# A change to a kernel

A Trainium2 kernel in raw Bass. Each change is traced through the code before it is run; then its result is given, and at the end why.

## The inputs

From the reference program:

~~~python
kernel_name = 'mk_prb_d1_jaxref_r4_5be171'
~~~

The reference program's inputs, by name, type and shape:

~~~text
L0_attn_x: float32 [8, 512, 256]
L0_attn_WQ: float32 [256, 256]
L0_attn_WK: float32 [256, 256]
L0_attn_WV: float32 [256, 256]
L0_attn_WO: float32 [256, 256]
L0_ffn_Wq: float32 [16, 256, 64]
L0_ffn_Wk: float32 [16, 256, 64]
L0_ffn_Wv: float32 [16, 8, 256, 64]
L0_ffn_Wo: float32 [16, 8, 64, 256]
L0_ffn_Wsel_v: float32 [16, 8, 256]
L0_ffn_Wsel_o: float32 [16, 8, 256]
L0_ffn_ln1_g: float32 [256]
L0_ffn_ln1_b: float32 [256]
L0_ffn_ln2_g: float32 [256]
L0_ffn_ln2_b: float32 [256]
L0_ffn_W1: float32 [256, 1024]
L0_ffn_b1: float32 [1024]
L0_ffn_W2: float32 [1024, 256]
L0_ffn_b2: float32 [256]
~~~

## The kernel

This version passes the check below. Parts that the changes do not touch are left out, as marked.

~~~python
from contextlib import ExitStack
import concourse.bass as bass
from concourse import mybir
B, S, D = 8, 512, 256
H = 16
CA = D // H
P, E = 64, 8
F = 1024
NROT = 32
HALF = NROT // 2
EPS = 1e-5
NP = 128
TT = S // NP
KC = D // NP
FC = F // NP
HP = H // 2
NQK = 4 * P
NA = 6 * CA
NPROJ = NQK + NA
EP = E // 2
G2 = 2 * E
STK = 6 * CA
BIG = 1e30
SIG_ONE = 17.4
UNITS = 16
HALF_U = 9
FILL = {9: [("pva", 0, 0), ("g", 0, 0), ("g", 0, 1)], 10: [("proj", 0, 0), ("proj", 0, 1)],
        11: [("o", 0, 0), ("proj", 0, 2)], 12: [("g", 0, 2), ("proj", 0, 3)], 13: [("o", 0, 1), ("g", 0, 3)],
        14: [("v", 1, 2), ("o", 0, 2)], 15: [("v", 1, 3), ("o", 0, 3)],
        0: [("v", 0, 1)], 1: [("v", 0, 2)], 2: [("g", 1, 2), ("o", 1, 1)], 3: [("g", 1, 3), ("o", 1, 2)],
        4: [("v", 0, 3)], 5: [("o", 1, 3)], 6: [("v", 1, 0)], 7: [("v", 1, 1)], 8: [("gt", 0, 0), ("pvb", 0, 0)]}
FRONT = [("gt", 1, 0), ("pvb", 1, 0), ("pva", 1, 0), ("g", 1, 0), ("g", 1, 1), ("v", 0, 0), ("o", 1, 0)]
FIRST, INNER, TAIL = range(3)
def of_last(job, u):
    if u is not None and u >= HALF_U:
        return job[0] != "proj"
    return job[0] in ("gt", "pvb", "pva", "g", "o") and job[1] == 1
ORDER = ([(j, of_last(j, u)) for u in range(HALF_U, UNITS) for j in FILL[u]] + [(j, of_last(j, None)) for j in FRONT]
         + [(j, of_last(j, u)) for u in range(HALF_U) for j in FILL[u]])
JOBS = [(j, last) for j, last in ORDER if j[0] != "o"]
NJ = len(JOBS)
LATE = [j for j, last in JOBS if last]
EARLY = [j for j, last in JOBS if not last]
START, NEXT, END = range(3)
XB = 4
X_START = [("xnT", 0), ("xnT", 1), ("gate", 0), ("gate", 1)]
X_OUT = [("aT", 0), ("aT", 1), ("wo", 0), ("wo", 1)]
X_JOBS = {START: X_START,
# ... lines 49 to 51 left out
NX = len(X_JOBS[NEXT])
PRIME = 6
def unit(u):
    return u // 8, (u % 8) // 2, u % 2 == 1
def place(kind, job):
    if kind == FIRST:
        return EARLY.index(job)
    if kind == TAIL:
        return HP * NJ - len(LATE) + LATE.index(job)
    return [j for j, _ in JOBS].index(job) - len(LATE)
def place_done(kind, job):
    if job[1] == 1:
        return place(kind, job)
    return (HP * NJ if kind == TAIL else 0) + [j for j, _ in JOBS].index(job) - len(LATE) - NJ
def x_place(kind, job):
    return X_JOBS[kind].index(job) - (XB if kind == START else 0)
def beside(kind, u):
    jobs = FRONT if u is None else FILL[u]
    return [j for j in jobs if kind == INNER or of_last(j, u) == (kind == TAIL)]
def build(nc, x, wqk, wv, wo, wsel, w_out, w1, w2, b1, rows, ident, ident_h, mask, sel, rope, rank, out):
    f32, bf16 = mybir.dt.float32, mybir.dt.bfloat16
    f32r = mybir.dt.float32r
    ALU, ACT, AX = mybir.AluOpType, mybir.ActivationFunctionType, mybir.AxisListType
    x_v = x.rearrange("b (t p) d -> b p t d", p=NP)
    out_v = out.rearrange("b (t p) d -> b p t d", p=NP)
    with ExitStack() as ctx:
        def sb(name, shape, dt=f32):
            return ctx.enter_context(nc.sbuf_tensor(name, shape, dt))
        def sem(name):
            return ctx.enter_context(nc.semaphore(name))
# ... lines 82 to 97 left out
        zero_hb = sb("zero_hb", [NP, S], bf16)
# ... lines 99 to 102 left out
        wo_sb = sb("wo_sb", [NP, 2 * EP, D])
# ... lines 104 to 107 left out
        xnT_l = sb("xnT_l", [NP, KC, S], f32r)
        stats = sb("stats", [NP, TT, 6])
        mv = sb("mv", [NP, TT, 2])
        var = sb("var", [NP, TT])
        root = sb("root", [NP, TT])
        rstd = sb("rstd", [NP, TT])
        logit = sb("logit", [NP, TT, 2 * H * E])
        sig = sb("sig", [NP, TT, 2 * H * E])
        gate = sb("gate", [NP, TT, 2 * H * E])
        pick = sb("pick", [NP, TT, 2 * H * E])
        best = sb("best", [NP, TT, 2 * H])
        hT = sb("hT", [NP, FC, S])
        a_sb = sb("a_sb", [NP, TT, D])
        acc = sb("acc", [NP, TT, D])
        resid = sb("resid", [NP, TT, D])
        fin = sb("fin", [NP, TT, D])
        raw = sb("raw", [NP, TT, NPROJ])
        rot = sb("rot", [NP, 4, TT, 4, HALF])
        q_s = sb("q_s", [NP, 2, S], f32r)
        k_h = sb("k_h", [NP, 2, S], f32r)
# ... lines 128 to 138 left out
        rden = sb("rden", [NP, 2, 2, TT])
        probs = sb("probs", [NP, 2, S])
        v_hl = sb("v_hl", [NP, TT, 2, 2 * P], f32r)
        ptb_h = sb("ptb_h", [NP, TT, S], f32r)
        ptb_l = sb("ptb_l", [NP, TT, S], f32r)
        o_low = sb("o_low", [P, S])
        pta = hT[:, 0:TT, :]
        gs = sb("gs", [NP, 2, 3, TT, E])
        gpart = sb("gpart", [NP, 2, TT, 3, E], bf16)
        gT = sb("gT", [NP, S], bf16)
        oT = sb("oT", [NP, S])
        u_sb = sb("u_sb", [NP, 2, S])
        va = sb("va", [NP, TT, 2 * CA])
        s1 = rot[:].rearrange("q a t g c -> q (a t g c)").rearrange("q (t d) -> q t d", t=TT)
        s1T = probs
        aT = vm
        bank = [ctx.enter_context(nc.psum_tensor(f"bank{i}", [NP, S], f32)) for i in range(8)]
        ybank = [bank[0], bank[1]]
# ... lines 157 to 164 left out
        wo_in = [sem("wo_in0"), sem("wo_in1")]
        out_stored = sem("out_stored")
# ... lines 167 to 173 left out
        y_free = sem("y_free")
        s1_ready = sem("s1_ready")
        resid_ready = sem("resid_ready")
        batch_done = sem("batch_done")
        w_full = sem("w_full")
        w_free = [sem("w_free0"), sem("w_free1")]
        rope_ready = sem("rope_ready")
        va_ready = sem("va_ready")
        stack_ready = sem("stack_ready")
        v_ready = sem("v_ready")
# ... lines 184 to 186 left out
        t_full = sem("t_full")
        t_free = [sem("t_free_expert"), sem("t_free_causal")]
        t_high = sem("t_high")
        o_half = sem("o_half")
        qk_full, qk_high, qk_low = sem("qk_full"), sem("qk_high"), sem("qk_low")
        stack_full, stack_out = sem("stack_full"), sem("stack_out")
        wv_split = [sem("wv_split0"), sem("wv_split1")]
        xnT_high = sem("xnT_high")
        xnT_split = sem("xnT_split")
        v_split = sem("v_split")
        gpart_ready = sem("gpart_ready")
        o_done = sem("o_done")
        dve_step = sem("dve_step")
        batch_step = sem("batch_step")
        pool_step = sem("pool_step")
        block = ctx.enter_context(nc.Block())
        @block.sync
        def _(sp):
            for dst, src in ((ident_sb[:], ident), (ident_hb[:], ident_h), (mask_sb[:], mask), (sel_sb[:], sel),
                             (rope_sb[:], rope), (rank_sb[:], rank), (b1_sb[:], b1), (rows_sb[:], rows),
                             (wsel_sb[:], wsel), (w_out_sb[:], w_out), (w1_sb[:], w1), (w2_sb[:], w2)):
                sp.dma_start(dst, src).then_inc(consts_in, 16)
            def load_x(b):
                sp.dma_start(x_sb[:], x_v[bass.ds(b, 1), :, :, :].rearrange("b p t d -> p (b t) d")).then_inc(x_in, 16)
            def load_pair(b, p):
                it = b * HP + p
                sp.wait_ge(rope_ready, it + PRIME)
                sp.dma_start(wqk_sb[:], wqk[bass.ds(p, 1), :, :, :].rearrange("o q k n -> (o q) k n")).then_inc(wqk_in, 16)
                for j in range(2):
                    sp.wait_ge(wv_split[j], it + PRIME)
                    sp.dma_start(wv_sb[:, :, j * E * P:(j + 1) * E * P], wv[bass.ds(p, 1), :, :, j * E * P:(j + 1) * E * P].rearrange("o q k n -> (o q) k n")).then_inc(wv_in[j], 16)
                for j in range(2):
                    sp.wait_ge(o_done, it * (2 * EP) + (j - 1) * EP + PRIME)
                    sp.dma_start(wo_sb[:, j * EP:(j + 1) * EP, :], wo[bass.ds(p, 1), :, j * EP:(j + 1) * EP, :].rearrange("o q k n -> (o q) k n")).then_inc(wo_in[j], 16)
            def store(b):
                sp.wait_ge(batch_done, b + 1 + PRIME)
                sp.dma_start(out_v[bass.ds(b, 1), :, :, :].rearrange("b p t d -> p (b t) d"), fin[:]).then_inc(out_stored, 16)
            load_x(0)
            with sp.Fori(0, HP) as p:
                load_pair(0, p)
            with sp.Fori(1, B) as b:
                sp.wait_ge(resid_ready, b + PRIME)
                load_x(b)
                load_pair(b, 0)
                store(b - 1)
                with sp.Fori(1, HP) as p:
                    load_pair(b, p)
            store(B - 1)
            sp.wait_ge(out_stored, B * 16 + PRIME)
        @block.gpsimd
        def _(pool):
            nc.gpsimd.memset(zero_hb[:], 0.0).then_inc(zeroed, 1)
            nc.gpsimd.memset(first_pool[:], 0.0).then_inc(zeroed, 1)
            for i, s in enumerate(wv_split):
                nc.gpsimd.memset(primer[:, i:i + 1], 0.0).then_inc(s, PRIME)
            nc.gpsimd.memset(gT[:], 0.0).then_inc(zeroed, 1)
            with pool.Fori(0, B) as b:
                def w_read(kind, b, p, job):
                    at = place(kind, job)
                    pool.wait_ge(w_free[at % 2], b * (HP * NJ // 2) + p * (NJ // 2) + at // 2 + 1 + PRIME)
                def pair(b, p, kind):
                    it = b * HP + p
                    last_it = it - 1 if kind == INNER else b * HP + (HP - 1)
                    n = 0
                    STEPS = 8
                    def made(ins):
                        nonlocal n
                        n += 1
                        ins.then_inc(pool_step, 1)
                        pool.wait_ge(pool_step, (last_it + 1 if kind != FIRST else it) * STEPS - (kind != FIRST) + n)
                    def split_wv(j):
                        cols = slice(j * E * P, (j + 1) * E * P)
                        pool.wait_ge(wv_in[j], it * 16 + 16)
                        pool.wait_ge(v_ready, it * (2 * TT) + (j - 1) * TT + PRIME)
                        made(nc.gpsimd.tensor_tensor(wv_h[:, :, cols], wv_sb[:, :, cols], zero_hb[:, None, :].to_broadcast([NP, KC, E * P]), ALU.add))
                        nc.gpsimd.tensor_tensor(wv_l[:, :, cols], wv_sb[:, :, cols], wv_h.bitcast(f32)[:, :, cols], ALU.subtract).then_inc(wv_split[j], 1)
                    def split_v(j, of):
                        pool.wait_ge(v_ready, of * (2 * TT) + TT * j + TT + PRIME)
                        made(nc.gpsimd.tensor_tensor(v_hl[:, :, j, 0:P], v_sb[:, :, j, :], zero_hb[:, 0:TT * P].rearrange("q (t c) -> q t c", t=TT), ALU.add))
                        nc.gpsimd.tensor_tensor(v_hl[:, :, j, P:2 * P], v_sb[:, :, j, :], v_hl.bitcast(f32)[:, :, j, 0:P], ALU.subtract).then_inc(v_split, 1)
                    if kind == TAIL:
                        split_v(1, last_it)
                        return
# ... lines 270 to 287 left out
                    nc.gpsimd.tensor_copy(sk[:, :, 3:5, :], pk[:, :, 0:2, :])
                    nc.gpsimd.tensor_copy(sk[:, :, 5, :], pk[:, :, 0, :]).then_inc(stack_ready, 1)
                    if kind == INNER:
                        split_v(1, last_it)
                    split_wv(1)
                    if kind == INNER:
                        w_read(kind, b, p, ("pva", 1, 0))
                    nc.gpsimd.tensor_tensor(va[:], raw[:, :, NQK + 4 * CA:], zero_hb[:, 0:TT * 2 * CA].rearrange("q (t c) -> q t c", t=TT), ALU.add).then_inc(va_ready, 1)
                    split_v(0, it)
                    assert n == STEPS - (kind == FIRST), n
                for k in range(KC):
                    at = x_place(START, ("xnT", k))
                    pool.wait_ge(x_free[at % XB], b * (NX // XB) + 1 + at // XB + 1 + PRIME)
                    nc.gpsimd.tensor_tensor(xnT_h[:, k, :], xnT[:, k, :], zero_hb[:], ALU.add).then_inc(xnT_high, 1)
                    pool.wait_ge(xnT_high, b * KC + k + 1)
                    nc.gpsimd.tensor_tensor(xnT_l[:, k, :], xnT[:, k, :], xnT_h.bitcast(f32)[:, k, :], ALU.subtract).then_inc(xnT_split, 1)
                pair(b, 0, FIRST)
                with pool.Fori(1, HP) as p:
# ... lines 306 to 308 left out
        def _(pe):
            pe.wait_ge(consts_in, 12 * 16)
            pe.wait_ge(zeroed, 3)
            for i, s in enumerate((w_full, o_done, t_full)):
                nc.tensor.matmul(bank[7][:, 16 * i:16 * i + 16], zero_hb[:, 0:NP], zero_hb[:, 0:16], start=True, stop=True).then_inc(s, PRIME)
            def three(out, chunks):
                n = 0
                for lh, ll, rh, rl in chunks:
                    for lhs, rhs in ((lh, rh), (lh, rl), (ll, rh)):
                        n += 1
                        last = nc.tensor.matmul(out, lhs, rhs, start=n == 1, stop=n == 3 * len(chunks))
                return last
            def x_bank(b, kind, job):
                at = x_place(kind, job)
                pe.wait_ge(x_free[at % XB], b * (NX // XB) + 1 + at // XB + PRIME)
                return xbank[at % XB]
            def x_read(b, kind, name):
                for i in range(2):
                    at = x_place(kind, (name, i))
                    pe.wait_ge(x_free[at % XB], b * (NX // XB) + 1 + at // XB + 1 + PRIME)
            def turn_rows(b, kind, name, src):
                for k in range(KC):
                    o = x_bank(b, kind, (name, k))
                    for t in range(TT):
                        mm = nc.tensor.transpose(o[:, t * NP:(t + 1) * NP], src[:, t, k * NP:(k + 1) * NP], ident_sb[:])
                    mm.then_inc(x_full, 1)
            def rows_of(b, kind, name, lhs, w, chunks):
                for i in range(TT // 2):
                    o = x_bank(b, kind, (name, i))
                    for t in (2 * i, 2 * i + 1):
                        for k in range(chunks):
                            mm = nc.tensor.matmul(o[:, (t % 2) * D:(t % 2 + 1) * D], lhs[:, k, t * NP:(t + 1) * NP], w[:, k, :], start=k == 0, stop=k == chunks - 1)
                    mm.then_inc(x_full, 1)
            def hidden(b, kind, f):
                o = x_bank(b, kind, ("f1", f))
                for k in range(KC):
                    mm = nc.tensor.matmul(o[:], w1_sb[:, k, f * NP:(f + 1) * NP], s1T[:, k, :], start=k == 0, stop=k == KC - 1)
                mm.then_inc(x_full, 1)
            def clear_sums(b):
                pe.wait_ge(y_free, b * 2 + PRIME)
                for y in ybank:
                    nc.tensor.matmul(y[:], zero_hb[:, 0:NP], zero_hb[:], start=True, stop=True, skip_group_check=True)
            def causal_out(b):
                pe.wait_ge(exp_done, b * (HP * UNITS) + HP * UNITS + PRIME)
                for free in t_free:
                    pe.wait_ge(free, b * (HP * UNITS // 2) + HP * UNITS // 2 + PRIME)
                at = place(TAIL, ("pva", 1, 0))
                pe.wait_ge(w_free[at % 2], b * (HP * NJ // 2) + at // 2 + 1 + PRIME)
                turn_rows(b, NEXT, "aT", a_sb)
                x_read(b, NEXT, "aT")
                rows_of(b, NEXT, "wo", aT, w_out_sb, KC)
            def norm_turned(b, kind, of):
                pe.wait_ge(xn_ready, of + 1)
                turn_rows(b, kind, "xnT", xn)
            def gate_logits(b, kind):
                x_read(b, kind, "xnT")
                rows_of(b, kind, "gate", xnT, wsel_sb, KC)
# ... lines 366 to 379 left out
            def pair(b, p, kind):
                it = b * HP + p
                last_it = it - 1 if kind == INNER else b * HP + (HP - 1)
                def w_bank(job):
                    at = place(kind, job)
                    pe.wait_ge(w_free[at % 2], b * (HP * NJ // 2) + p * (NJ // 2) + at // 2 + PRIME)
                    return wbank[at % 2]
                def w_read(job):
                    at = place(kind, job)
                    pe.wait_ge(w_free[at % 2], b * (HP * NJ // 2) + p * (NJ // 2) + at // 2 + 1 + PRIME)
                def project_in(t):
                    if t == 0:
                        pe.wait_ge(wqk_in, it * 16 + 16)
                    o = w_bank(("proj", 0, t))
                    for k in range(KC):
                        mm = nc.tensor.matmul(o[:, 0:NPROJ], xnT[:, k, t * NP:(t + 1) * NP], wqk_sb[:, k, :], start=k == 0, stop=k == KC - 1)
                    mm.then_inc(w_full, 1)
                def values(j, t, of):
                    o = w_bank(("v", j, t))
                    if t == 0:
                        pe.wait_ge(wv_split[j], of + 1 + PRIME)
                        pe.wait_ge(xnT_split, b * KC + KC)
                    cols = slice(j * E * P, (j + 1) * E * P)
                    three(o[:], [(xnT_h[:, k, t * NP:(t + 1) * NP], xnT_l[:, k, t * NP:(t + 1) * NP],
                                  wv_h[:, k, cols], wv_l[:, k, cols]) for k in range(KC)]).then_inc(w_full, 1)
                def scores(u, of):
                    j, qt, causal = unit(u)
                    pe.wait_ge(exp_done, of * UNITS + u - 1 + PRIME)
                    o = sbank[u % 2]
                    qs = slice(qt * NP, (qt + 1) * NP)
                    if causal:
                        nc.tensor.matmul(o[:, 0:(qt + 1) * NP], stackT[:, j, qs], stackT[:, 2 + j, 0:(qt + 1) * NP], start=True, stop=False)
                        mm = nc.tensor.matmul(o[:, qs], ident_hb[:], mask_sb[:], start=False, stop=True)
                    else:
                        nc.tensor.matmul(o[:], q_s[:, j, qs], k_h[:, j, :], start=True, stop=False)
                        mm = nc.tensor.matmul(o[:], q_s[:, j, qs], k_l[:, j, :], start=False, stop=True)
                    mm.then_inc(s_full, 1)
                def turn(u, of):
                    j, qt, causal = unit(u)
                    pe.wait_ge(t_free[u % 2], of * (UNITS // 2) + u // 2 + PRIME)
                    pe.wait_ge(exp_done, of * UNITS + u + 1 + PRIME)
                    for c in range(qt + 1 if causal else TT):
                        mm = nc.tensor.transpose(tbank[u % 2][:, c * NP:(c + 1) * NP], probs[:, u % 2, c * NP:(c + 1) * NP], ident_sb[:])
                    mm.then_inc(t_full, 1)
                def gate_rows(j, of):
                    o = w_bank(("gt", j, 0))
                    pe.wait_ge(gpart_ready, of * 2 + j + 1)
                    for t in range(TT):
                        mm = nc.tensor.transpose(o.bitcast(bf16)[0:3 * E, t * NP:(t + 1) * NP], gpart[:, j, t].rearrange("q s e -> q (s e)"), ident_hb[:])
                    mm.then_inc(w_full, 1)
                def attend(j, of):
                    o = w_bank(("pvb", j, 0))
                    pe.wait_ge(v_split, of * 2 + j + 1)
                    pe.wait_ge(t_free[0], of * (UNITS // 2) + TT * j + TT + PRIME)
                    for k in range(TT):
                        nc.tensor.matmul(o[:], v_hl[:, k, j, :], ptb_h[:, k, :], start=k == 0, stop=False)
                        mm = nc.tensor.matmul(o[:], v_hl[:, k, j, :], ptb_l[:, k, :], start=False, stop=k == TT - 1)
                    mm.then_inc(w_full, 1)
                def attend_causal(j, of):
                    o = w_bank(("pva", j, 0))
                    pe.wait_ge(va_ready, of + 1)
                    pe.wait_ge(t_free[1], of * (UNITS // 2) + TT * j + TT + PRIME)
                    for qt in range(TT):
                        for k in range(qt + 1):
                            mm = nc.tensor.matmul(o[:, qt * CA:(qt + 1) * CA], pta[:, k, qt * NP:(qt + 1) * NP], va[:, k, j * CA:(j + 1) * CA], start=k == 0, stop=k == qt)
                    mm.then_inc(w_full, 1)
                def spread(j, e):
                    if e == 0:
                        at = place_done(kind, ("gt", j, 0))
                        pe.wait_ge(w_free[at % 2], b * (HP * NJ // 2) + p * (NJ // 2) + at // 2 + 1 + PRIME)
                    o = w_bank(("g", j, e))
                    nc.tensor.matmul(o[:], sel_sb[:, e, :], gT[:], start=True, stop=True).then_inc(w_full, 1)
                def project(j, e, of):
                    w_read(("g", j, e))
                    if e == 0:
                        pe.wait_ge(wo_in[j], of * 16 + 16)
                    for t in range(TT):
                        mm = nc.tensor.matmul(ybank[t // 2][:, (t % 2) * D:(t % 2 + 1) * D], u_sb[:, e % 2, t * NP:(t + 1) * NP], wo_sb[:, j * EP + e, :], start=False, stop=False, skip_group_check=True)
                    mm.then_inc(o_done, 1)
                def do(job, u):
                    name, j, n = job
                    of = last_it if of_last(job, u) else it
                    if name == "proj":
                        project_in(n)
                    elif name == "v":
                        values(j, n, of)
                    elif name == "gt":
                        gate_rows(j, of)
                    elif name == "pvb":
                        attend(j, of)
                    elif name == "pva":
                        attend_causal(j, of)
                    elif name == "g":
                        spread(j, n)
                    else:
                        project(j, n, of)
                if kind == FIRST:
                    for t in range(TT):
                        project_in(t)
                else:
                    for u in range(HALF_U, UNITS):
# ... lines 481 to 485 left out
                if kind == TAIL:
# ... lines 487 to 492 left out
                    return
                pe.wait_ge(rope_ready, it + 1 + PRIME)
                pe.wait_ge(exp_done, it * UNITS + PRIME)
                if kind == FIRST:
                    for free in x_free:
                        pe.wait_ge(free, b * (NX // XB) + 1 + PRIME)
                for i in range(2):
                    for t in range(TT):
                        mm = nc.tensor.transpose(sbank[i][:, t * NP:(t + 1) * NP], raw[:, t, i * 2 * P:(i + 1) * 2 * P], ident_sb[:])
                    mm.then_inc(qk_full, 1)
                jobs = beside(kind, None)
                for job in jobs[:2] if kind == INNER else []:
# ... lines 505 to 523 left out
            def pairs(b):
                with pe.Fori(1, HP) as p:
                    pair(b, p, INNER)
                pair(b, 0, TAIL)
# ... lines 528 to 539 left out
        def _(act):
# ... lines 541 to 543 left out
            def roots(n):
                act.wait_ge(var_ready, n + 1)
                nc.scalar.activation(root[:], var[:], ACT.Sqrt).then_inc(root_ready, 1)
            def x_out(b, kind, job, dst, func=ACT.Copy, part=lambda o: o[:], **kw):
                at = x_place(kind, job)
                act.wait_ge(x_full, b * NX + XB + at + 1)
                nc.scalar.activation(dst, part(xbank[at % XB]), func, **kw).then_inc(x_free[at % XB], 1)
            def turned_out(b, kind, name, dst):
                for k in range(KC):
                    x_out(b, kind, (name, k), dst[:, k, :])
            def gates_out(b, kind):
                for i in range(TT // 2):
                    x_out(b, kind, ("gate", i), logit[:, 2 * i:2 * i + 2, :], part=lambda o: o[:].rearrange("q (t n) -> q t n", t=2))
                for i in range(TT // 2):
                    at = x_place(kind, ("gate", i))
                    act.wait_ge(x_free[at % XB], b * (NX // XB) + 1 + at // XB + 1 + PRIME)
                nc.scalar.activation(sig[:], logit[:], ACT.Sigmoid).then_inc(sig_ready, 1)
            def between(b, kind):
                roots(b * 3 + 1)
                turned_out(b, kind, "s1T", s1T)
                for f in range(FC):
                    x_out(b, kind, ("f1", f), hT[:, f, :], func=ACT.Relu, bias=b1_sb[:, f:f + 1])
                    if kind == NEXT and f == 0:
                        roots(b * 3 + 2)
                    elif kind == NEXT and f == 3:
                        turned_out(b, kind, "xnT", xnT)
                    elif kind == NEXT and f == 4:
                        gates_out(b, kind)
            def pair(b, p, kind, after_last=False):
                it = b * HP + p
                last_it = it - 1 if kind == INNER else b * HP + (HP - 1)
                def drain(job, dst, part, done=None):
                    at = place(kind, job)
                    act.wait_ge(w_full, b * (HP * NJ) + p * NJ + at + 1 + PRIME)
                    nc.scalar.activation(dst, part(wbank[at % 2]), ACT.Copy).then_inc(w_free[at % 2] if done is None else done, 1)
                def exps(u, of):
                    j, qt, causal = unit(u)
                    w = (qt + 1) * NP if causal else S
                    act.wait_ge(bias_ready, of * UNITS + u + 1)
                    act.wait_ge(t_full, of * UNITS + u - 1 + PRIME)
                    nc.scalar.activation(probs[:, u % 2, 0:w], sbank[u % 2][:, 0:w], ACT.Exp, bias=bias[:, u:u + 1],
                                         scale=CA ** -0.5 if causal else P ** -0.5,
                                         accum_out=den[:, j, int(causal), qt:qt + 1]).then_inc(exp_done, 1)
                def turned(u, of):
                    j, qt, causal = unit(u)
                    act.wait_ge(t_full, of * UNITS + u + 1 + PRIME)
                    n = qt + 1 if causal else TT
                    dst = pta if causal else ptb_h
                    nc.scalar.activation(dst[:, 0:n, qt * NP:(qt + 1) * NP], tbank[u % 2][:, 0:n * NP].rearrange("q (c m) -> q c m", m=NP),
                                         ACT.Copy).then_inc(t_free[1] if causal else t_high, 1)
                def do(job, u):
                    name, j, n = job
                    if name == "proj":
                        drain(job, raw[:, n, :], lambda o: o[:, 0:NPROJ])
                    elif name == "gt":
                        drain(job, gT[0:3 * E, :], lambda o: o.bitcast(bf16)[0:3 * E, 0:S])
                    elif name == "pvb":
                        drain(job, o_low[:], lambda o: o[P:NP, :], done=o_half)
                if kind == FIRST:
                    for t in range(TT):
                        do(("proj", 0, t), None)
                else:
                    for u in range(HALF_U, UNITS):
                        if u + 1 < UNITS:
                            exps(u + 1, last_it)
                        for job in beside(kind, u):
                            do(job, u)
                        turned(u, last_it)
                if kind == TAIL:
                    for job in beside(kind, None):
                        do(job, None)
                    turned_out(b, NEXT, "aT", aT)
                    return
                act.wait_ge(qk_full, it * 2 + 1)
                for j in range(2):
                    last = nc.scalar.activation(q_s[0:P, j, :], sbank[0][j * P:(j + 1) * P, :], ACT.Copy)
                last.then_inc(qk_high, 1)
                act.wait_ge(qk_full, it * 2 + 2)
                for h in range(2):
                    for j in range(2):
                        last = nc.scalar.activation(k_h[h * P:(h + 1) * P, j, :], sbank[1][j * P:(j + 1) * P, :], ACT.Copy)
                last.then_inc(qk_high, 1)
                jobs = beside(kind, None)
                for job in jobs[:2] if kind == INNER else []:
                    do(job, None)
                for i in range(2):
                    act.wait_ge(stack_full, it * 2 + i + 1)
                    nc.scalar.activation(stackT[:, 2 * i:2 * i + 2, :], tbank[i].bitcast(bf16)[0:STK, :].rearrange("q (g s) -> q g s", g=2),
                                         ACT.Copy).then_inc(stack_out, 1)
                for job in jobs[2:] if kind == INNER else jobs:
                    do(job, None)
# ... lines 635 to 642 left out
            def pairs(b):
                with act.Fori(1, HP) as p:
                    pair(b, p, INNER)
                pair(b, 0, TAIL)
# ... lines 647 to 656 left out
            roots(B * 3 - 1)
        @block.vector
        def _(dve):
            SSTEPS, BSTEPS, PSTEPS, LSTEPS = 21, 41, 28, 11
            dve.wait_ge(consts_in, 12 * 16)
            dve.wait_ge(zeroed, 3)
            for i, s in enumerate((v_ready, rope_ready, y_free, batch_done, out_stored, resid_ready)):
                nc.vector.memset(first_dve[:, i:i + 1], 0.0).then_inc(s, PRIME)
            base = nb = 0
            def made(ins):
                nonlocal nb
                nb += 1
                ins.then_inc(batch_step, 1)
                dve.wait_ge(batch_step, base + nb)
            def normalize(dst, src, n):
                for t in range(TT):
# ... lines 673 to 677 left out
                made(last)
                nc.vector.tensor_scalar(var[:], mv[:, :, 1], EPS, None, ALU.add).then_inc(var_ready, 1)
                dve.wait_ge(root_ready, n + 1)
                made(nc.vector.reciprocal(rstd[:], root[:]))
                made(nc.vector.tensor_tensor(root[:], var[:], rstd[:], ALU.mult))
# ... lines 683 to 688 left out
            def row(i):
                return rows_sb[:, i:i + 1, :].to_broadcast([NP, TT, D])
            def norm_in(of, n):
                dve.wait_ge(x_in, of * 16 + 16)
                normalize(xn, x_sb, n).then_inc(xn_ready, 1)
# ... lines 694 to 719 left out
            def x_sum(b, kind, name, dst, add):
                for i in range(TT // 2):
                    at = x_place(kind, (name, i))
                    dve.wait_ge(x_full, b * NX + XB + at + 1)
                    last = nc.vector.tensor_tensor(dst[:, 2 * i:2 * i + 2, :], xbank[at % XB][:].rearrange("q (t d) -> q t d", t=2), add[:, 2 * i:2 * i + 2, :], ALU.add)
                    last.then_inc(x_free[at % XB], 1)
# ... lines 726 to 744 left out
            def finish(b, kind):
                made(nc.vector.tensor_tensor(acc[:], acc[:], row(4), ALU.add))
                made(normalize(acc, acc, b * 3 + (3 if kind == NEXT else 2)))
                made(nc.vector.tensor_tensor(acc[:], acc[:], row(2), ALU.mult))
                made(nc.vector.tensor_tensor(acc[:], acc[:], row(3), ALU.add))
                if kind == END:
                    dve.wait_ge(out_stored, b * 16 + PRIME)
                nc.vector.tensor_tensor(fin[:], acc[:], resid[:], ALU.add).then_inc(batch_done, 1)
                assert kind == END or nb == BSTEPS, nb
            def pair(b, p, kind, after_last=False):
# ... lines 755 to 757 left out
                def step(ins):
                    nonlocal n_p
                    n_p += 1
                    ins.then_inc(dve_step, 1)
                    if kind == FIRST:
                        dve.wait_ge(dve_step, it * PSTEPS + n_p)
                    else:
                        dve.wait_ge(dve_step, last_it * PSTEPS + (PSTEPS - LSTEPS) + n_p)
                def w_filled(job):
                    at = place(kind, job)
                    dve.wait_ge(w_full, b * (HP * NJ) + p * NJ + at + 1 + PRIME)
                    return wbank[at % 2], w_free[at % 2]
                def w_read(job):
                    at = place(kind, job)
                    dve.wait_ge(w_free[at % 2], b * (HP * NJ // 2) + p * (NJ // 2) + at // 2 + 1 + PRIME)
                def v_gate(j, t):
                    o, free = w_filled(("v", j, t))
                    g = gates[:, t, 0, j * E:(j + 1) * E].unsqueeze(2).to_broadcast([NP, E, P])
                    nc.vector.tensor_tensor(vm[:, t % 2, :].rearrange("q (e c) -> q e c", e=E), o[:].rearrange("q (e c) -> q e c", e=E), g, ALU.mult).then_inc(free, 1)
                    w_read(("v", j, t))
                    nc.vector.tensor_reduce(v_sb[:, t, j, :], vm[:, t % 2, :].rearrange("q (e c) -> q c e", e=E), AX.X, ALU.add).then_inc(v_ready, 1)
                def row_peak(u, of):
                    j, qt, causal = unit(u)
                    dve.wait_ge(s_full, of * UNITS + u + 1)
                    step(nc.vector.tensor_reduce(peak[:, u:u + 1], sbank[u % 2][:, 0:(qt + 1) * NP if causal else S], AX.X, ALU.max))
                    nc.vector.tensor_scalar(bias[:, u:u + 1], peak[:, u:u + 1], -(CA ** -0.5 if causal else P ** -0.5), None, ALU.mult).then_inc(bias_ready, 1)
                def t_low(u, of):
                    qs = slice(unit(u)[1] * NP, (unit(u)[1] + 1) * NP)
                    dve.wait_ge(t_high, of * (UNITS // 2) + u // 2 + 1)
                    nc.vector.tensor_tensor(ptb_l[:, :, qs], tbank[0][:].rearrange("q (c m) -> q c m", m=NP), ptb_h.bitcast(f32)[:, :, qs], ALU.subtract).then_inc(t_free[0], 1)
                def gate_parts(j, of):
                    dve.wait_ge(exp_done, of * UNITS + 8 * j + 8 + PRIME)
                    step(nc.vector.reciprocal(rden[:, j], den[:, j]))
                    step(nc.vector.tensor_tensor(gs[:, j, 0], gates[:, :, 1, j * E:(j + 1) * E], rden[:, j, 0, :].unsqueeze(2).to_broadcast([NP, TT, E]), ALU.mult))
                    step(nc.vector.tensor_copy(gpart[:, j, :, 0, :], gs[:, j, 0]))
                    step(nc.vector.tensor_tensor(gs[:, j, 1], gs[:, j, 0], gpart[:, j, :, 0, :], ALU.subtract))
                    step(nc.vector.tensor_copy(gpart[:, j, :, 1, :], gs[:, j, 1]))
                    nc.vector.tensor_tensor(gpart[:, j, :, 2, :], gs[:, j, 1], gpart[:, j, :, 1, :], ALU.subtract).then_inc(gpart_ready, 1)
                def a_rows(j):
                    o, free = w_filled(("pva", j, 0))
                    at = (HP - 1) * 2 * CA + j * CA if kind == TAIL else p * (2 * CA) + (j - 2) * CA
                    nc.vector.tensor_tensor(a_sb[:, :, bass.ds(at, CA)], o[:, 0:TT * CA].rearrange("q (t c) -> q t c", t=TT),
                                            rden[:, j, 1, :].unsqueeze(2).to_broadcast([NP, TT, CA]), ALU.mult).then_inc(free, 1)
                def o_sum(j, of):
                    o, free = w_filled(("pvb", j, 0))
                    dve.wait_ge(o_half, of * 2 + j + 1)
                    nc.vector.tensor_tensor(oT[0:P, :], o[0:P, :], o_low[:], ALU.add)
                    nc.vector.tensor_tensor(oT[P:NP, :], o[0:P, :], o_low[:], ALU.add).then_inc(free, 1)
                def u_gate(j, e, of):
                    if e == 0:
                        at = place_done(kind, ("pvb", j, 0))
                        dve.wait_ge(w_free[at % 2], b * (HP * NJ // 2) + p * (NJ // 2) + at // 2 + 1 + PRIME)
                    o, free = w_filled(("g", j, e))
                    dve.wait_ge(o_done, of * (2 * EP) + j * EP + e - 1 + PRIME)
                    nc.vector.tensor_tensor(u_sb[:, e % 2, :], o[:], oT[:], ALU.mult).then_inc(free, 1)
                def rotate():
                    for t in (TT - 2, TT - 1):
                        w_read(("proj", 0, t))
                    head = raw[:, :, 0:NQK].rearrange("q t (g c) -> q t g c", g=4)
                    a, c = head[:, :, :, 0:HALF], head[:, :, :, HALF:NROT]
                    cos = rope_sb[:, 0].unsqueeze(2).to_broadcast([NP, TT, 4, HALF])
                    sin = rope_sb[:, 1].unsqueeze(2).to_broadcast([NP, TT, 4, HALF])
                    nc.vector.tensor_tensor(rot[:, 0], a, cos, ALU.mult)
                    nc.vector.tensor_tensor(rot[:, 1], c, sin, ALU.mult)
                    nc.vector.tensor_tensor(rot[:, 2], a, sin, ALU.mult)
                    step(nc.vector.tensor_tensor(rot[:, 3], c, cos, ALU.mult))
                    nc.vector.tensor_tensor(a, rot[:, 0], rot[:, 1], ALU.subtract)
                    nc.vector.tensor_tensor(c, rot[:, 2], rot[:, 3], ALU.add).then_inc(rope_ready, 1)
                def do(job, u):
                    name, j, n = job
                    of = last_it if of_last(job, u) else it
                    if name == "v":
                        v_gate(j, n)
                    elif name == "pvb":
                        o_sum(j, of)
                    elif name == "pva":
                        a_rows(j)
                    elif name == "g":
                        u_gate(j, n, of)
                def tiles(units, of, end):
                    for u in units:
                        if u + 1 < end:
                            row_peak(u + 1, of)
                        if unit(u)[2]:
                            t_low(u - 1, of)
                        for job in beside(kind, u):
                            do(job, u)
                        if u % 8 == 7:
                            gate_parts(u // 8, of)
                        if u == UNITS - 2 and kind == INNER:
                            rotate()
# ... lines 849 to 853 left out
                if kind == TAIL:
# ... lines 855 to 857 left out
                    for i in range(TT // 2):
                        at = x_place(NEXT, ("wo", i))
                        dve.wait_ge(x_free[at % XB], b * (NX // XB) + 1 + at // XB + 1 + PRIME)
                    nc.vector.memset(peak[:], 0.0).then_inc(resid_ready, 1)
                    for u in range(HALF_U):
                        for job in beside(kind, u):
# ... lines 864 to 882 left out
            def pairs(b):
                with dve.Fori(1, HP) as p:
                    pair(b, p, INNER)
                pair(b, 0, TAIL)
# ... lines 887 to 897 left out
def kernel(**inputs):
# ... lines 899 to 904 left out
    def chunks(w):
        return np.ascontiguousarray(w.reshape(-1, NP, w.shape[1]).transpose(1, 0, 2))
# ... lines 907 to 936 left out
    args = [nc.dram_tensor("in_" + k, v.shape, mb.dt.from_np(v.dtype), kind="ExternalInput").ap() for k, v in arrays.items()]
    out = nc.dram_tensor("out", (B, S, D), mb.dt.float32, kind="ExternalOutput").ap()
# ... lines 939 to 942 left out
~~~

## The check

Each version is built for the chip and then run in the instruction-level simulator with its race detector on. The run must end, and the outputs must be finite and agree with the reference within bounds. A version can fail by a data race, a semaphore race, a deadlock, NaN or inf, wrong values, a read of memory that it has not written, or a refusal by the build. The simulator fills memory that was never written with NaN and refuses most reads of bytes that still belong to an earlier tile.

## Change 1, to the kernel above

~~~diff
--- before.py
+++ after.py
@@ -24,20 +24,21 @@
 SIG_ONE = 17.4
 UNITS = 16
 HALF_U = 9
-FILL = {9: [("pva", 0, 0), ("g", 0, 0), ("g", 0, 1)], 10: [("proj", 0, 0), ("proj", 0, 1)],
-        11: [("o", 0, 0), ("proj", 0, 2)], 12: [("g", 0, 2), ("proj", 0, 3)], 13: [("o", 0, 1), ("g", 0, 3)],
-        14: [("v", 1, 2), ("o", 0, 2)], 15: [("v", 1, 3), ("o", 0, 3)],
-        0: [("v", 0, 1)], 1: [("v", 0, 2)], 2: [("g", 1, 2), ("o", 1, 1)], 3: [("g", 1, 3), ("o", 1, 2)],
-        4: [("v", 0, 3)], 5: [("o", 1, 3)], 6: [("v", 1, 0)], 7: [("v", 1, 1)], 8: [("gt", 0, 0), ("pvb", 0, 0)]}
-FRONT = [("gt", 1, 0), ("pvb", 1, 0), ("pva", 1, 0), ("g", 1, 0), ("g", 1, 1), ("v", 0, 0), ("o", 1, 0)]
+FILL = {9: [("pva", 0, 0), ("g", 0, 0), ("g", 0, 1)], 10: [("u", 0, 0), ("proj", 0, 0), ("proj", 0, 1), ("u", 0, 1)],
+        11: [("o", 0, 0), ("proj", 0, 2)], 12: [("g", 0, 2), ("proj", 0, 3)], 13: [("u", 0, 2), ("o", 0, 1), ("g", 0, 3)],
+        14: [("v", 1, 2), ("u", 0, 3), ("o", 0, 2)], 15: [("v", 1, 3), ("o", 0, 3)],
+        0: [("v", 0, 1), ("o", 1, 0)], 1: [("v", 0, 2)], 2: [("g", 1, 2), ("o", 1, 1)], 3: [("g", 1, 3), ("u", 1, 2)],
+        4: [("v", 0, 3), ("o", 1, 2), ("u", 1, 3)], 5: [("o", 1, 3)], 6: [("v", 1, 0)], 7: [("v", 1, 1)],
+        8: [("gt", 0, 0), ("pvb", 0, 0)]}
+FRONT = [("gt", 1, 0), ("pvb", 1, 0), ("pva", 1, 0), ("g", 1, 0), ("g", 1, 1), ("u", 1, 0), ("v", 0, 0), ("u", 1, 1)]
 FIRST, INNER, TAIL = range(3)
 def of_last(job, u):
     if u is not None and u >= HALF_U:
         return job[0] != "proj"
-    return job[0] in ("gt", "pvb", "pva", "g", "o") and job[1] == 1
+    return job[0] in ("gt", "pvb", "pva", "g", "u", "o") and job[1] == 1
 ORDER = ([(j, of_last(j, u)) for u in range(HALF_U, UNITS) for j in FILL[u]] + [(j, of_last(j, None)) for j in FRONT]
          + [(j, of_last(j, u)) for u in range(HALF_U) for j in FILL[u]])
-JOBS = [(j, last) for j, last in ORDER if j[0] != "o"]
+JOBS = [(j, last) for j, last in ORDER if j[0] not in ("u", "o")]
 NJ = len(JOBS)
 LATE = [j for j, last in JOBS if last]
 EARLY = [j for j, last in JOBS if not last]
@@ -111,14 +112,23 @@
         var = sb("var", [NP, TT])
         root = sb("root", [NP, TT])
         rstd = sb("rstd", [NP, TT])
-        logit = sb("logit", [NP, TT, 2 * H * E])
-        sig = sb("sig", [NP, TT, 2 * H * E])
         gate = sb("gate", [NP, TT, 2 * H * E])
-        pick = sb("pick", [NP, TT, 2 * H * E])
         best = sb("best", [NP, TT, 2 * H])
-        hT = sb("hT", [NP, FC, S])
+        with ExitStack() as short:
+            def sb_between(name, shape):
+                return short.enter_context(nc.sbuf_tensor(name, shape, f32))
+            hT = sb_between("hT", [NP, FC, S])
+            logit = sb_between("logit", [NP, TT, 2 * H * E])
+            sig = sb_between("sig", [NP, TT, 2 * H * E])
+            pick = sb_between("pick", [NP, TT, 2 * H * E])
+            acc = sb_between("acc", [NP, TT, D])
+        pta = sb("pta", [NP, TT, S])
+        wo_h = sb("wo_h", [NP, 2 * EP, D], f32r)
+        wo_l = sb("wo_l", [NP, 2 * EP, D], f32r)
+        u_h = sb("u_h", [NP, 2, S], f32r)
+        u_l = sb("u_l", [NP, 2, S], f32r)
+        u_sb = sb("u_sb", [NP, 2, S])
         a_sb = sb("a_sb", [NP, TT, D])
-        acc = sb("acc", [NP, TT, D])
         resid = sb("resid", [NP, TT, D])
         fin = sb("fin", [NP, TT, D])
         raw = sb("raw", [NP, TT, NPROJ])
@@ -142,12 +152,10 @@
         ptb_h = sb("ptb_h", [NP, TT, S], f32r)
         ptb_l = sb("ptb_l", [NP, TT, S], f32r)
         o_low = sb("o_low", [P, S])
-        pta = hT[:, 0:TT, :]
         gs = sb("gs", [NP, 2, 3, TT, E])
         gpart = sb("gpart", [NP, 2, TT, 3, E], bf16)
         gT = sb("gT", [NP, S], bf16)
         oT = sb("oT", [NP, S])
-        u_sb = sb("u_sb", [NP, 2, S])
         va = sb("va", [NP, TT, 2 * CA])
         s1 = rot[:].rearrange("q a t g c -> q (a t g c)").rearrange("q (t d) -> q t d", t=TT)
         s1T = probs
@@ -190,6 +198,8 @@
         o_half = sem("o_half")
         qk_full, qk_high, qk_low = sem("qk_full"), sem("qk_high"), sem("qk_low")
         stack_full, stack_out = sem("stack_full"), sem("stack_out")
+        u_high, u_ready = sem("u_high"), sem("u_ready")
+        wo_split = [sem("wo_split0"), sem("wo_split1")]
         wv_split = [sem("wv_split0"), sem("wv_split1")]
         xnT_high = sem("xnT_high")
         xnT_split = sem("xnT_split")
@@ -216,7 +226,7 @@
                     sp.wait_ge(wv_split[j], it + PRIME)
                     sp.dma_start(wv_sb[:, :, j * E * P:(j + 1) * E * P], wv[bass.ds(p, 1), :, :, j * E * P:(j + 1) * E * P].rearrange("o q k n -> (o q) k n")).then_inc(wv_in[j], 16)
                 for j in range(2):
-                    sp.wait_ge(o_done, it * (2 * EP) + (j - 1) * EP + PRIME)
+                    sp.wait_ge(wo_split[j], it + PRIME)
                     sp.dma_start(wo_sb[:, j * EP:(j + 1) * EP, :], wo[bass.ds(p, 1), :, j * EP:(j + 1) * EP, :].rearrange("o q k n -> (o q) k n")).then_inc(wo_in[j], 16)
             def store(b):
                 sp.wait_ge(batch_done, b + 1 + PRIME)
@@ -237,7 +247,7 @@
         def _(pool):
             nc.gpsimd.memset(zero_hb[:], 0.0).then_inc(zeroed, 1)
             nc.gpsimd.memset(first_pool[:], 0.0).then_inc(zeroed, 1)
-            for i, s in enumerate(wv_split):
+            for i, s in enumerate((*wv_split, *wo_split)):
                 nc.gpsimd.memset(primer[:, i:i + 1], 0.0).then_inc(s, PRIME)
             nc.gpsimd.memset(gT[:], 0.0).then_inc(zeroed, 1)
             with pool.Fori(0, B) as b:
@@ -248,7 +258,7 @@
                     it = b * HP + p
                     last_it = it - 1 if kind == INNER else b * HP + (HP - 1)
                     n = 0
-                    STEPS = 8
+                    STEPS = 10
                     def made(ins):
                         nonlocal n
                         n += 1
@@ -260,6 +270,13 @@
                         pool.wait_ge(v_ready, it * (2 * TT) + (j - 1) * TT + PRIME)
                         made(nc.gpsimd.tensor_tensor(wv_h[:, :, cols], wv_sb[:, :, cols], zero_hb[:, None, :].to_broadcast([NP, KC, E * P]), ALU.add))
                         nc.gpsimd.tensor_tensor(wv_l[:, :, cols], wv_sb[:, :, cols], wv_h.bitcast(f32)[:, :, cols], ALU.subtract).then_inc(wv_split[j], 1)
+                    def split_wo(j):
+                        part_j = slice(j * EP, (j + 1) * EP)
+                        pool.wait_ge(wo_in[j], it * 16 + 16)
+                        pool.wait_ge(o_done, it * (2 * EP) + (j - 1) * EP + PRIME)
+                        zeros = zero_hb[:].rearrange("q (a n) -> q a n", a=2)[:, :, None, :].to_broadcast([NP, 2, 2, D])
+                        made(nc.gpsimd.tensor_tensor(wo_h[:, part_j, :].rearrange("q (a c) n -> q a c n", a=2), wo_sb[:, part_j, :].rearrange("q (a c) n -> q a c n", a=2), zeros, ALU.add))
+                        nc.gpsimd.tensor_tensor(wo_l[:, part_j, :], wo_sb[:, part_j, :], wo_h.bitcast(f32)[:, part_j, :], ALU.subtract).then_inc(wo_split[j], 1)
                     def split_v(j, of):
                         pool.wait_ge(v_ready, of * (2 * TT) + TT * j + TT + PRIME)
                         made(nc.gpsimd.tensor_tensor(v_hl[:, :, j, 0:P], v_sb[:, :, j, :], zero_hb[:, 0:TT * P].rearrange("q (t c) -> q t c", t=TT), ALU.add))
@@ -293,7 +310,11 @@
                     if kind == INNER:
                         w_read(kind, b, p, ("pva", 1, 0))
                     nc.gpsimd.tensor_tensor(va[:], raw[:, :, NQK + 4 * CA:], zero_hb[:, 0:TT * 2 * CA].rearrange("q (t c) -> q t c", t=TT), ALU.add).then_inc(va_ready, 1)
+                    if kind == FIRST:
+                        pool.wait_ge(batch_done, b + PRIME)
+                    split_wo(0)
                     split_v(0, it)
+                    split_wo(1)
                     assert n == STEPS - (kind == FIRST), n
                 for k in range(KC):
                     at = x_place(START, ("xnT", k))
@@ -450,11 +471,13 @@
                     o = w_bank(("g", j, e))
                     nc.tensor.matmul(o[:], sel_sb[:, e, :], gT[:], start=True, stop=True).then_inc(w_full, 1)
                 def project(j, e, of):
-                    w_read(("g", j, e))
+                    pe.wait_ge(u_ready, of * (2 * EP) + j * EP + e + 1 + PRIME)
                     if e == 0:
-                        pe.wait_ge(wo_in[j], of * 16 + 16)
+                        pe.wait_ge(wo_split[j], of + 1 + PRIME)
                     for t in range(TT):
-                        mm = nc.tensor.matmul(ybank[t // 2][:, (t % 2) * D:(t % 2 + 1) * D], u_sb[:, e % 2, t * NP:(t + 1) * NP], wo_sb[:, j * EP + e, :], start=False, stop=False, skip_group_check=True)
+                        ts = slice(t * NP, (t + 1) * NP)
+                        for u, w in ((u_h, wo_h), (u_h, wo_l), (u_l, wo_h)):
+                            mm = nc.tensor.matmul(ybank[t // 2][:, (t % 2) * D:(t % 2 + 1) * D], u[:, e % 2, ts], w[:, j * EP + e, :], start=False, stop=False, skip_group_check=True)
                     mm.then_inc(o_done, 1)
                 def do(job, u):
                     name, j, n = job
@@ -471,7 +494,7 @@
                         attend_causal(j, of)
                     elif name == "g":
                         spread(j, n)
-                    else:
+                    elif name == "o":
                         project(j, n, of)
                 if kind == FIRST:
                     for t in range(TT):
@@ -599,6 +622,12 @@
                         drain(job, gT[0:3 * E, :], lambda o: o.bitcast(bf16)[0:3 * E, 0:S])
                     elif name == "pvb":
                         drain(job, o_low[:], lambda o: o[P:NP, :], done=o_half)
+                    elif name == "u":
+                        of = last_it
+                        at = place(kind, ("g", j, n))
+                        act.wait_ge(w_free[at % 2], b * (HP * NJ // 2) + p * (NJ // 2) + at // 2 + 1 + PRIME)
+                        act.wait_ge(o_done, of * (2 * EP) + j * EP + n - 1 + PRIME)
+                        nc.scalar.activation(u_h[:, n % 2, :], u_sb[:, n % 2, :], ACT.Copy).then_inc(u_high, 1)
                 if kind == FIRST:
                     for t in range(TT):
                         do(("proj", 0, t), None)
@@ -613,6 +642,9 @@
                     for job in beside(kind, None):
                         do(job, None)
                     turned_out(b, NEXT, "aT", aT)
+                    for u in range(HALF_U):
+                        for job in beside(kind, u):
+                            do(job, u)
                     return
                 act.wait_ge(qk_full, it * 2 + 1)
                 for j in range(2):
@@ -660,7 +692,7 @@
             SSTEPS, BSTEPS, PSTEPS, LSTEPS = 21, 41, 28, 11
             dve.wait_ge(consts_in, 12 * 16)
             dve.wait_ge(zeroed, 3)
-            for i, s in enumerate((v_ready, rope_ready, y_free, batch_done, out_stored, resid_ready)):
+            for i, s in enumerate((v_ready, rope_ready, y_free, batch_done, out_stored, resid_ready, u_ready)):
                 nc.vector.memset(first_dve[:, i:i + 1], 0.0).then_inc(s, PRIME)
             base = nb = 0
             def made(ins):
@@ -808,8 +840,11 @@
                         at = place_done(kind, ("pvb", j, 0))
                         dve.wait_ge(w_free[at % 2], b * (HP * NJ // 2) + p * (NJ // 2) + at // 2 + 1 + PRIME)
                     o, free = w_filled(("g", j, e))
-                    dve.wait_ge(o_done, of * (2 * EP) + j * EP + e - 1 + PRIME)
+                    dve.wait_ge(u_ready, of * (2 * EP) + j * EP + e - 1 + PRIME)
                     nc.vector.tensor_tensor(u_sb[:, e % 2, :], o[:], oT[:], ALU.mult).then_inc(free, 1)
+                def u_low(j, e, of):
+                    dve.wait_ge(u_high, of * (2 * EP) + j * EP + e + 1)
+                    nc.vector.tensor_tensor(u_l[:, e % 2, :], u_sb[:, e % 2, :], u_h.bitcast(f32)[:, e % 2, :], ALU.subtract).then_inc(u_ready, 1)
                 def rotate():
                     for t in (TT - 2, TT - 1):
                         w_read(("proj", 0, t))
@@ -834,6 +869,8 @@
                         a_rows(j)
                     elif name == "g":
                         u_gate(j, n, of)
+                    elif name == "u":
+                        u_low(j, n, of)
                 def tiles(units, of, end):
                     for u in units:
                         if u + 1 < end:
~~~

### Trace

1. The hunks in order.
 - FILL/FRONT gain "u" jobs, and "o" 1,0 moves from FRONT to unit 0. `of_last` and `JOBS` learn "u".
 - `logit`, `sig`, `pick`, `hT` and `acc` move into a short stack. `pta` becomes its own buffer, and `wo_h`, `wo_l`, `u_h`, `u_l` are new. `u_sb` moves.
 - New semaphores are `u_high`, `u_ready` and `wo_split[2]`.
 - SP's wo load waits on `wo_split`. Pool primes it and runs `split_wo`, with STEPS 10 and a `batch_done` wait.
 - PE `project` uses three f32r products. ACT does "u" and gets a new TAIL loop. DVE primes `u_ready`, changes the `u_gate` wait and adds `u_low`.

2. Space per partition. The removed or moved buffers were hT 16384, logit/sig/pick 12288, acc 4096 and u_sb 4096, together 36864 bytes. The short set is 16384+12288+4096 = 32768. The new set is pta 8192, wo_h 8192, wo_l 8192, u_h 4096, u_l 4096 and u_sb 4096 = 36864. Footprint is the larger, 36864: no growth.

3. Overlaps, taking stack placement: hT f0..3 lies under pta and hT f4..7 under wo_h. logit and sig lie under wo_l, pick under u_h, and acc under u_l. u_sb lies past the short set.

4. Job table. JOBS without "u" and "o" still has 11 entries for units 9..15, 6 in FRONT and 9 in units 0..8, so NJ = 26. Their order is unchanged, so every `place` value and bank parity stays.

5. Is the u ring safe? Let i = j*4+e.
 - `u_gate` i waits `u_ready` for i-1 counts, so `u_low` i-2 has read `u_sb` slot i%2. That step followed `u_high` i-2, so ACT has read it too.
 - ACT waits for g's `w_free` at+1, which `u_gate` increments on its write. It then waits `o_done` i-1, so PE finished i-2 with `u_h`.
 - `u_low` waits `u_high` i+1, which carries the same `o_done` wait for `u_l`.
 - PE waits `u_ready` i+1, after both halves. The first trip gives i-1 = -1 plus PRIME, which the primer meets.

6. Could the ring deadlock?
 - u(0,0) and u(0,1) are in unit 10, o(0,0) in 11. u(0,2) in 13 needs one o_done, from unit 11. u(0,3) in 14 needs two, from o(0,1) in 13.
 - In FRONT, u(1,0) needs 3 and u(1,1) needs 4, given by unit 15. u(1,2) in unit 3 needs 5, and o(1,0) is in unit 0. u(1,3) in unit 4 needs 6, and o(1,1) is in unit 2; o(1,1) needs u_ready 6, met in FRONT.
 - g(0,3) follows u(0,2) inside unit 13, and needs only u_ready 2. No cycle appears.

7. FIRST has no u job, since `of_last` is true for all of them there. TAIL does u(1,0) and u(1,1) in the FRONT loop, before ACT's aT copies, and u(1,2) and u(1,3) in the added loop after them. `of = last_it` is right in both kinds. PE's TAIL order (487 to 492) is left out. DVE's printed TAIL loop over HALF_U follows the "wo" reads, and the moved o(1,0) is in the unit loop before u(1,2), the first that needs it.

8. wo flow.
 - SP waits `wo_split[j]` ≥ it+PRIME, that is, the split of pair it-1. That increment sits on the last read of `wo_sb`, and the first read was awaited by `made`.
 - `split_wo(0)` waits o_done it*8-4, the previous pair's j=0 half. `split_wo(1)` waits it*8, reached at unit 5 of the current pair.
 - Pool has done `split_v(0)` before that wait, and its next work is for the next pair, so attend at unit 8 is not held. SP's stalled j=1 load follows its wqk and wv loads of the next pair, so unit 10's projections have data.

9. Step counts. Two `made` calls are added, so INNER plus carry-over is 10 and FIRST is 9. For pair 1, `it*10 - 1 + n` starts at 9+n, matching FIRST's nine. TAIL gives 10*HP-1+1 = 80, and the next batch starts at 80+n. Consistent.

10. Operands. zero_hb [128,512] becomes [128,2,1,256], then [128,2,2,256]; wo part [128,4,256] splits to [128,2,2,256]. All is SBUF on GpSimd, which the Trainium skill allows (only PSUM is barred). Each matmul writes 256 fp32 columns, half a bank, without start, on bits set by `clear_sums`. High and low come from rounding to f32r and subtracting, as for v, and hh+hl+lh keeps accuracy.

11. Does `wo_h`/`wo_l` overwrite live hT, logit or sig? For b>0 Pool waits `batch_done` ≥ b+PRIME, incremented by `finish` of b-1. That reads `acc` as the last user, and acc needs the products of hT. `assert ... nb == BSTEPS` at the end of `finish` suggests the batch's selection steps on DVE precede it, covering sig and logit; `choose` itself is left out. For b=0 the wait is met at once; there Pool's stack work, behind rotated `raw`, precedes `split_wo(0)`, with DVE's start selection expected earlier. The stack wait is in omitted lines.

12. Does that wait deadlock? `finish` may run inside pair FIRST (`after_last`). Pool has then already released wv_split, stack and va. DVE needs `v_split` only through attend at unit 8. PE waits all x banks free before scores, so acc's inputs are already drained. No cycle is visible.

13. Reverse direction: hT f4..7 are written from `hidden`, which reads s1T. s1 stands on the y sums, so all projects are complete, and with them the reads of wo_h, wo_l, u_h, u_l. logit follows f 4. acc is DVE's; its first write is in omitted lines, presumably the second FFN sum. pta over hT f0..3 is the old alias.

14. Primers: `first_dve` now uses column 6 and `primer` columns 2 and 3. Their widths are in omitted lines, so a bound is not checked here.

15. Weighing: nothing printed fails. The riskiest access is `split_wo` writing over hT, logit and sig, closed by `pool.wait_ge(batch_done, b + PRIME)`. Residual doubt rests on unseen lines. The forecast is a pass.

Verdict before the run: it passes the check (chance of passing: 80 in 100).

### Result

The version failed with a data race.

~~~text
RaceCondition: Single-core race (core 0)
WRITE(wo_l) without proper synchronization with prior op READ(logit) which is DVE instruction #27, but this WRITE is only synchronized with DVE instructions through #26.
Prior Instruction I-3896 : DVE TensorScalarPtr wait:S[x_free3]>=7 out=[dt.float32@gate_set:[[1024, 128], [1, 1024]]] in=[dt.float32@logit_set:[[1024, 128], [1, 1024]], 17.4] op0=AluOpType.min reverse0=False op1=AluOpType.bypass reverse1=False apply_transpose=False is_tensor_scalar_addr=False is_scalar_tensor_tensor=False is_tensor_tensor_scan=False negate_second_output=False  update:S[batch_step]++1
Current Instruction I-275 :  PL TensorTensor wait:S[pool_step]>=R[Pool_tmp_272] out=[dt.float32r@wo_l_set:[[2048, 128], [1, 1024]]] in=[dt.float32@wo_sb_set:[[2048, 128], [1, 1024]], dt.float32@wo_h_set:[[2048, 128], [1, 1024]]] op=AluOpType.subtract  update:S[wo_split0]++1
~~~

## Trying a fix

`WRITE(wo_l)` is the Pool subtract of `split_wo(0)`: 1024 elements, update `wo_split0`. The prior op is DVE's read of `logit` into `gate`. Its wait `x_free3`>=7 is 0+1-1+1+PRIME, the START gate of batch 0. `logit` lies under the first half of `wo_l`, `sig` under the second. The added `pool.wait_ge(batch_done, b + PRIME)` needs only 6 there, which the primer gives. The remaining waits reach DVE #26, the read is #27. The move of `logit` and `sig` into the short stack, with that wait, set the fault off. A repair needs an event after the selection. `split_v(0, it)` waits for four `v_ready` counts, each behind a `v_gate` that reads `gates`, so both wo splits belong after it. No new semaphore is needed.

~~~diff
--- before.py
+++ after.py
@@ -311,8 +311,8 @@
                         w_read(kind, b, p, ("pva", 1, 0))
                     nc.gpsimd.tensor_tensor(va[:], raw[:, :, NQK + 4 * CA:], zero_hb[:, 0:TT * 2 * CA].rearrange("q (t c) -> q t c", t=TT), ALU.add).then_inc(va_ready, 1)
+                    split_v(0, it)
                     if kind == FIRST:
                         pool.wait_ge(batch_done, b + PRIME)
                     split_wo(0)
-                    split_v(0, it)
                     split_wo(1)
                     assert n == STEPS - (kind == FIRST), n
~~~

The v_ready wait covers DVE instructions after the batch's gate selection, so `logit` and `sig` are read before Pool writes `wo_l`; `batch_done` still guards `hT`. Step counts and space do not change. `split_wo(0)` now starts after v(0,3) in unit 4, while its first use is o(0,0) in unit 11 of the following half, and attend needs only `v_split`, so no cycle appears. The risk is a second overlap or ordering fault in left-out lines that this race hid. Chance of passing: 82 in 100.

The patched version passed the check.

The pass confirms that putting `split_wo(0)` behind `split_v(0, it)` cures the fault; `split_wo(1)` already stood behind it. The patched version was not run on a chip. That DVE makes its gate selection before the first `v_gate` is inferred from the read of `gates`; the selection and the definition of `gates` are in left-out lines, and the pass agrees with the inference. The order is wider than needed: INNER pairs also lose the chance to split wo's first half before the j=0 values.

## Why change 1 failed

The deciding rule is the check's: a write over reused bytes must be ordered after the old reader has finished. Between two engines that takes a wait, direct or through other engines, that cannot be met before then. Before the change `logit` had bytes of its own and Pool did no wo work, so no such order was needed. The Trainium skill's overview calls unsynced concurrent access to one memory a real hazard, so a chip can corrupt gate logits whenever Pool arrives early (not run).

The trace in hindsight. Step 11 came upon the fault and let it go. It wrote that for b=0 the `batch_done` wait "is met at once", then closed with "DVE's start selection expected earlier", which is an expectation of timing and orders nothing.

It also leaned on Pool's stack work "behind rotated `raw`". The part of that work printed here gives no such dependence: `rotate` rewrites `raw[:, :, 0:NQK]`, while the `va` instruction reads `raw[:, :, NQK + 4 * CA:]`. Any other tie lies in left-out lines, and the run showed that none reached far enough.

Step 3's own map of `wo_l` over `logit` and `sig`, taken with step 11's remark on b=0, was enough to doubt the reuse before the run. Step 15 then named that same wait as the closing line without its b=0 exception. The table, ring and step counts in steps 4, 5 and 9 recount correctly.

To carry over. When a buffer is laid over another that is used once before the loop as well as inside it, evaluate each guarding wait at the first trip: a threshold met by its primer orders nothing that comes after the primer, so the start-up readers must be covered by some other ordering.
